# A change to a kernel

A Trainium2 kernel in Tile for eight cores. Each change is traced through the code before it is run; then its result is given, and at the end why.

## The inputs

From the reference program:

~~~python
kernel_name = 'mk_conv_seq_d1_conv_nhwc256_r2_4ada1e'
~~~

The reference program's inputs, by name, type and shape, before any split over the cores:

~~~text
x: bfloat16 [16, 32, 32, 128]
L0_conv_ln_gamma: bfloat16 [128]
L0_conv_ln_beta: bfloat16 [128]
L0_conv_mlp_w1: bfloat16 [32, 4]
L0_conv_mlp_b1: bfloat16 [32]
L0_conv_mlp_w2: bfloat16 [4, 32]
L0_conv_mlp_b2: bfloat16 [4]
L0_conv_in_w: bfloat16 [256, 128]
L0_conv_in_b: bfloat16 [256]
L0_conv_gru_wih_f: bfloat16 [384, 256]
L0_conv_gru_whh_f: bfloat16 [384, 128]
L0_conv_gru_bih_f: bfloat16 [384]
L0_conv_gru_bhh_f: bfloat16 [384]
L0_conv_gru_wih_b: bfloat16 [384, 256]
L0_conv_gru_whh_b: bfloat16 [384, 128]
L0_conv_gru_bih_b: bfloat16 [384]
L0_conv_gru_bhh_b: bfloat16 [384]
L0_conv_out_w: bfloat16 [128, 256]
L0_conv_out_b: bfloat16 [128]
~~~

## The kernel

This version passes the check below.

~~~python
import numpy as np
import ml_dtypes
import concourse.bass as bass
import concourse.tile as tile
from concourse import mybir
from concourse.libnrt import PhysicalAddress, get_dma_mask_from_physical, logical_to_physical_core_id
from contextlib import ExitStack
F32, BF16, F16, I32 = mybir.dt.float32, mybir.dt.bfloat16, mybir.dt.float16, mybir.dt.int32
AF = mybir.ActivationFunctionType
ALU = mybir.AluOpType
AX = mybir.AxisListType.X
L, K, NCH, G = 16, 24, 64, 2
NG = 68
ORDER = [8, 7, 9, 6, 10, 5, 11, 4, 12, 3, 13, 2, 14, 1, 15, 0]
def input_shard_spec():
    return {"x": (("core_a", "core_b", "hbm"), None, None, None)}
def _consts():
    p = np.arange(128)
    i, row, half = p // 64, (p % 64) // 2, p % 2
    srow = np.zeros((128, 32), np.float32)
    srow[p, row] = 1
    edge = np.zeros((128, 32), np.float32)
    for r in range(1, 31):
        edge[row == r + 1, r] = 1
        edge[row == r - 1, r] = -1
    mask = np.zeros((128, 2, 2, 16), np.float32)
    mask[p, i, half, :] = 1
    R = np.zeros((32, 34), np.float32)
    src = np.clip((np.arange(32, dtype=np.float32) + 0.5) * np.float32(34 / 32) - 0.5, 0, 33)
    i0 = np.floor(src).astype(int)
    i1 = np.minimum(i0 + 1, 33)
    w = src - i0
    R[np.arange(32), i0] += 1 - w
    R[np.arange(32), i1] += w
    P = np.zeros((34, 32), np.float32)
    P[np.arange(1, 33), np.arange(32)] = 1
    P[0, 1] = 1
    P[33, 30] = 1
    AT = np.zeros((128, 32), np.float32)
    AT[:32] = (R @ P).T
    wv = np.full(32, 3.0, np.float32)
    wv[[0, 31]] = 2
    W = np.zeros((128, 32), np.float32)
    W[:32] = np.outer(wv, wv) / 9.0 / 1024.0
    e127 = np.zeros((128, 128), np.float32)
    e127[0, 127] = 1
    pack = np.concatenate([srow, edge, mask.reshape(128, 64), AT, -AT, W], axis=1).astype(np.float32)
    idb = np.concatenate([np.eye(128), e127], axis=1).astype(ml_dtypes.bfloat16)
    return pack, idb
def kernel(tc, ins, outs):
    nc = tc.nc
    x, out = ins["x"], outs[0]
    P = lambda n: ins["L0_conv_" + n]
    pack, idb = _consts()
    packT = nc.inline_tensor(pack, name="c_pack")
    idbT = nc.inline_tensor(idb, name="c_idb")
    V, S, T, GP = nc.vector, nc.scalar, nc.tensor, nc.gpsimd
    PS = bass.MemoryType.PSUM
    fl = lambda ap: ap.rearrange("p a b -> p (a b)")
    with ExitStack() as es:
        per = es.enter_context(tc.tile_pool(name="per", bufs=1))
        wrk = es.enter_context(tc.tile_pool(name="wrk", bufs=3))
        S.preload_act_table(AF.Sqrt)
        xh = per.tile([128, 16, 128], BF16, name="xh")
        xsrc = x[:, :, :, :].flatten().rearrange("(p t c) -> p t c", p=128, t=16)
        nc.sync.dma_start(out=xh[:, 0:8, :], in_=xsrc[:, 0:8, :])
        nc.scalar.dma_start(out=xh[:, 8:16, :], in_=xsrc[:, 8:16, :])
        wih, whh = {}, {}
        for d in "fb":
            wih[d] = per.tile([128, 3, 256], BF16, name="wih" + d)
            whh[d] = per.tile([128, 3, 128], BF16, name="whh" + d)
        inw = per.tile([128, 2, 128], BF16, name="inw")
        oww = per.tile([128, 256], BF16, name="oww")
        idt = per.tile([128, 256], BF16, name="idt")
        nc.sync.dma_start(out=idt[:], in_=idbT[:, :])
        nc.scalar.dma_start(out=wih["f"][:], in_=P("gru_wih_f")[:, :].rearrange("(k p) d -> p k d", p=128))
        nc.sync.dma_start(out=wih["b"][:], in_=P("gru_wih_b")[:, :].rearrange("(k p) d -> p k d", p=128))
        nc.sync.dma_start(out=inw[:], in_=P("in_w")[:, :].rearrange("(k p) c -> p k c", p=128))
        nc.sync.dma_start(out=whh["f"][:], in_=P("gru_whh_f")[:, :].rearrange("(k p) d -> p k d", p=128))
        nc.sync.dma_start(out=whh["b"][:], in_=P("gru_whh_b")[:, :].rearrange("(k p) d -> p k d", p=128))
        nc.sync.dma_start(out=oww[:], in_=P("out_w")[:, :])
        identb, e127 = idt[:, 0:128], idt[0:1, 128:256]
        cp = per.tile([128, 224], F32, name="cp")
        gcol = per.tile([128, 1], BF16, name="gcol")
        gb = per.tile([128, 2, 128], BF16, name="gb")
        brow = {}
        with nc.allow_non_contiguous_dma(reason="small parameter rows"):
            GP.dma_start(out=gcol[:], in_=P("ln_gamma")[:].rearrange("(p k) -> p k", k=1))
            GP.dma_start(out=gb[:, 0, :], in_=P("ln_gamma")[:].partition_broadcast(128))
            GP.dma_start(out=cp[:], in_=packT[:, :])
            GP.dma_start(out=gb[:, 1, :], in_=P("ln_beta")[:].partition_broadcast(128))
            inb = per.tile([128, 2], BF16, name="inb")
            GP.dma_start(out=inb[:], in_=P("in_b")[:].rearrange("(k p) -> p k", p=128))
            for d in "fb":
                brow[d] = per.tile([1, 768], BF16, name="brow" + d)
                GP.dma_start(out=brow[d][:, 0:384], in_=P("gru_bih_" + d)[:].rearrange("(a k) -> a k", a=1))
                GP.dma_start(out=brow[d][:, 384:768], in_=P("gru_bhh_" + d)[:].rearrange("(a k) -> a k", a=1))
            w1 = per.tile([32, 32, 4], BF16, name="w1")
            GP.dma_start(out=w1[:].rearrange("p a b -> p (a b)"), in_=P("mlp_w1")[:, :].flatten().partition_broadcast(32))
            b1 = per.tile([1, 32], BF16, name="b1")
            GP.dma_start(out=b1[:], in_=P("mlp_b1")[:].rearrange("(a k) -> a k", a=1))
            w2 = per.tile([32, 4], BF16, name="w2")
            GP.dma_start(out=w2[:], in_=P("mlp_w2")[:, :].rearrange("a b -> b a"))
            b2 = per.tile([1, 4], BF16, name="b2")
            GP.dma_start(out=b2[:], in_=P("mlp_b2")[:].rearrange("(a k) -> a k", a=1))
            ob = per.tile([128, 128], BF16, name="ob")
            GP.dma_start(out=ob[:], in_=P("out_b")[:].partition_broadcast(128))
        srow, edge, msk = cp[:, 0:32], cp[:, 32:64], cp[:, 64:128].rearrange("p (a b) -> p a b", a=4)
        AT, nAT, Wt = cp[0:32, 128:160], cp[0:32, 160:192], cp[0:32, 192:224]
        WxT, WhT, WhN = {}, {}, {}
        for d in "fb":
            WxT[d] = per.tile([128, 512], F16, name="WxT" + d)
            WhT[d] = per.tile([128, 384], F16, name="WhT" + d)
            WhN[d] = per.tile([128, 256], F16, name="WhN" + d)
        WoT = per.tile([128, 2, 128], F16, name="WoT")
        ident16 = per.tile([128, 128], F16, name="ident16")
        ones = per.tile([1, 128], F32, name="ones")
        xT = per.tile([128, 16, G, NG], F16, name="xT")
        xTv = per.tile([128, 16, G, NG], F16, name="xTv")
        xnh = per.tile([128, 16, 128], F16, name="xnh")
        V.memset(xnh[:, :, 127:128], 1.0)
        V.memset(ones[:], 1.0)
        V.tensor_copy(ident16[:], identb)
        GP.memset(xT[:, :, :, 0:2], 0.0)
        GP.memset(xT[:, :, :, 66:68], 0.0)
        with tc.tile_pool(name="pp", bufs=3, space=PS) as pp, tc.tile_pool(name="pt", bufs=2, space=PS) as pt, tc.tile_pool(name="pg", bufs=2, space=PS) as pg:
            xr = per.tile([128, 16, 128], BF16, name="xr")
            gs_ps = pg.tile([128, 16, 1], F32, name="gs_ps", tag="pg")
            for b in range(4):
                ps = pt.tile([128, 4, 128], F32, name="psr", tag="pt")
                for j in range(4):
                    T.matmul(ps[:, j, :], xh[:, b * 4 + j, :], identb, start=True, stop=True)
                S.copy(xr[:, b * 4 : b * 4 + 4, :], ps[:])
            for t in range(16):
                T.matmul(gs_ps[:, t, :], xr[:, t, :], gcol[:], start=True, stop=True)
            st = per.tile([128, 16, 6], F32, name="st")
            mv = per.tile([128, 16, 2], F32, name="mv")
            for t in range(16):
                V.bn_stats(st[:, t, :], xh[:, t, :])
            for t in range(16):
                V.bn_aggr(mv[:, t, :], st[:, t, :])
            rstd = per.tile([128, 16], F32, name="rstd")
            V.tensor_scalar(rstd[:], mv[:, :, 1], 1e-5, None, ALU.add)
            sq = S.activation(rstd[:], rstd[:], AF.Sqrt)
            pl = S.preload_act_table(AF.Sigmoid)
            tc.add_manual_dep(pl.ins, sq.ins.name, mybir.DependencyInfo(mybir.DependencyClass.NoSync, mybir.DependencyReason.DATA), reason="table order")
            V.reciprocal(rstd[:], rstd[:])
            X = per.tile([128, 2, 128], F32, name="X")
            X16 = per.tile([128, 2, 128], F16, name="X16")
            xb2 = per.tile([128, 2], F32, name="xb2")
            junk = per.tile([128, 128], F32, name="junk")
            for k2 in range(2):
                V.tensor_tensor_reduce(junk[:], inw[:, k2, :], gb[:, 1, :], 1.0, 0.0, ALU.mult, ALU.add, xb2[:, k2 : k2 + 1])
                GP.tensor_tensor(X[:, k2, :], inw[:, k2, :], gb[:, 0, :], ALU.mult)
                GP.tensor_scalar(X16[:, k2, 0:127], X[:, k2, 0:127], X[:, k2, 127:128], None, ALU.subtract)
            V.tensor_tensor(X16[:, :, 127], xb2[:], inb[:], ALU.add)
            gsum = per.tile([128, 1], F32, name="gsum")
            V.tensor_reduce(gsum[:], gb[:, 0, :], AX, ALU.add)
            V.tensor_scalar(gsum[:], gsum[:], -1.0, None, ALU.mult)
            gray = per.tile([128, 16], F32, name="gray")
            V.scalar_tensor_tensor(gray[:], mv[:, :, 0], gsum[:], gs_ps[:, :, 0], ALU.mult, ALU.add)
            V.scalar_tensor_tensor(gray[:], gray[:], 1.0 / 128, rstd[:], ALU.mult, ALU.mult)
            gx = per.tile([128, 4, 16], F32, name="gx")
            V.tensor_tensor(gx[:], msk, gray[:].rearrange("p (a b) -> p a b", a=1).to_broadcast([128, 4, 16]), ALU.mult)
            gxi = gx[:].rearrange("p (i h) t -> p i (h t)", i=2)
            dgx = per.tile([128, 2, 32], F32, name="dgx")
            GP.memset(dgx[:], 0.0)
            V.tensor_tensor(dgx[:, :, 1:31], gxi[:, :, 2:32], gxi[:, :, 0:30], ALU.subtract)
            D_ps = pg.tile([32, 2, 2, 32], F32, name="D_ps", tag="pg")
            for i in range(2):
                T.matmul(D_ps[:, 1, i, :], gxi[:, i, :], edge, start=True, stop=True)
            T.matmul(D_ps[:, 0, :, :], srow, dgx[:], start=True, stop=True)
            D = per.tile([32, 2, 2, 32], F32, name="D")
            S.activation(D[:], D_ps[:], AF.Abs)
            G_ps = pg.tile([32, 6, 32], F32, name="G_ps", tag="pg")
            T.matmul(G_ps[:, 0:2, :], AT, D[:, 0, :, :], start=True, stop=True)
            for i in range(2):
                T.matmul(G_ps[:, 2 + i, :], D[:, 1, i, :], AT, start=True, stop=True)
            for i in range(2):
                T.matmul(G_ps[:, 4 + i, :], AT, D[:, 0, i, :], start=True, stop=False)
                T.matmul(G_ps[:, 4 + i, :], D[:, 1, i, :], nAT, start=False, stop=True)
            Gw = per.tile([32, 6, 32], F32, name="Gw")
            V.tensor_tensor(Gw[:], G_ps[:], Wt.rearrange("p (a b) -> p a b", a=1).to_broadcast([32, 6, 32]), ALU.mult)
            Ssc = per.tile([32, 6], F32, name="Ssc")
            V.tensor_reduce(Ssc[:], Gw[:], AX, ALU.add, apply_absolute_value=True)
            w1c = per.tile([32, 3, 32], F32, name="w1c")
            V.scalar_tensor_tensor(w1c[:, 0, :], w1[:, :, 2], 0.5, w1[:, :, 0], ALU.mult, ALU.add)
            V.scalar_tensor_tensor(w1c[:, 1, :], w1[:, :, 2], 0.5, w1[:, :, 1], ALU.mult, ALU.add)
            V.tensor_copy(w1c[:, 2, :], w1[:, :, 3])
            b1f = per.tile([1, 32], F32, name="b1f")
            V.tensor_copy(b1f[:], b1[:])
            w2d = per.tile([32, 2, 3], F32, name="w2d")
            b2d = per.tile([1, 2, 3], F32, name="b2d")
            for i in range(2):
                for q, j in enumerate((0, 2, 3)):
                    V.tensor_tensor(w2d[:, i, q : q + 1], w2[:, 1:2], w2[:, j : j + 1], ALU.subtract)
                    V.tensor_tensor(b2d[:, i, q : q + 1], b2[:, 1:2], b2[:, j : j + 1], ALU.subtract)
            o32 = per.tile([32, 128], F32, name="o32")
            V.memset(o32[:], 1.0)
            h1_ps = pg.tile([32, G], F32, name="h1_ps", tag="pg")
            T.matmul(h1_ps[:], b1f[:], ones[:, 0:2], start=True, stop=False)
            for q in range(3):
                T.matmul(h1_ps[:], w1c[:, q, :], Ssc[:, 2 * q : 2 * q + 2], start=False, stop=(q == 2))
            h1e = per.tile([32, G, 3], F32, name="h1e")
            V.scalar_tensor_tensor(h1e[:], h1_ps[:].rearrange("p (a b) -> p a b", b=1).to_broadcast([32, 2, 3]), 0.0, w2d[:], ALU.max, ALU.mult)
            lg_ps = pg.tile([128, G, 3], F32, name="lg_ps", tag="pg")
            T.matmul(lg_ps[:], ones[:], b2d[:], start=True, stop=False)
            T.matmul(lg_ps[:], o32[:], h1e[:], start=False, stop=True)
            lgt = per.tile([128, G], F32, name="lgt")
            lgm = per.tile([128, G], F32, name="lgm")
            flag = per.tile([128, G], I32, name="flag")
            V.tensor_scalar(lgt[:], lg_ps[:, :, 0], 0.0, None, ALU.is_gt)
            V.tensor_reduce(lgm[:], lg_ps[:, :, 1:3], AX, ALU.min)
            V.scalar_tensor_tensor(flag[:], lgm[:], 0.0, lgt[:], ALU.is_ge, ALU.mult)
            def after(inst, first, d):
                if d == "b":
                    tc.add_manual_dep(inst.ins, first.ins.name, mybir.DependencyInfo(mybir.DependencyClass.NoSync, mybir.DependencyReason.DATA), reason="order")
            for di, d in enumerate("fb"):
                wT = per.tile([128, 2, 384], F16, name="wT" + d)
                for k2 in range(2):
                    ps = pp.tile([128, 512], F32, name="ps", tag="pp")
                    for k3 in range(3):
                        T.matmul(ps[:, k3 * 128 : k3 * 128 + 128], wih[d][:, k3, k2 * 128 : k2 * 128 + 128], identb, start=True, stop=True)
                    after(S.copy(wT[:, k2, :], ps[:, 0:384]), sq, d)
                ps = pp.tile([128, 512], F32, name="ps", tag="pp")
                for k3 in range(3):
                    T.matmul(ps[:, k3 * 128 : k3 * 128 + 128], whh[d][:, k3, :], identb, start=True, stop=True)
                T.matmul(ps[:, 384:512], oww[:, di * 128 : di * 128 + 128], identb, start=True, stop=True)
                after(S.copy(WhT[d][:], ps[:, 0:384]), sq, d)
                S.copy(WoT[:, di, :], ps[:, 384:512])
                GP.tensor_scalar(WhN[d][:, 0:128], WhT[d][:, 0:128], -1.0, None, ALU.mult)
                GP.tensor_scalar(WhN[d][:, 128:256], WhT[d][:, 256:384], -1.0, None, ALU.mult)
                ps = pp.tile([128, 512], F32, name="ps", tag="pp")
                br = brow[d]
                T.matmul(ps[:, 0:384], e127, br[:, 0:384], start=True, stop=False)
                T.matmul(ps[:, 0:256], e127, br[:, 384:640], start=False, stop=False)
                T.matmul(ps[:, 384:512], e127, br[:, 640:768], start=False, stop=False)
                T.matmul(ps[:, 0:384], X16[:, 0, :], wT[:, 0, :], start=False, stop=False)
                T.matmul(ps[:, 0:384], X16[:, 1, :], wT[:, 1, :], start=False, stop=True)
                S.copy(WxT[d][:], ps[:])
            nmr = per.tile([128, 16], F32, name="nmr")
            V.scalar_tensor_tensor(nmr[:], mv[:, :, 0], -1.0, rstd[:], ALU.mult, ALU.mult)
            for t in range(16):
                e = 0 if t % 5 == 4 else 1
                if e == 0:
                    S.activation(xnh[:, t, 0:127], xh[:, t, 0:127], AF.Identity, bias=nmr[:, t : t + 1], scale=rstd[:, t : t + 1])
                else:
                    (V if e == 1 else GP).tensor_scalar(xnh[:, t, 0:127], xh[:, t, 0:127], mv[:, t, 0:1], rstd[:, t : t + 1], ALU.subtract, ALU.mult)
            for b in range(4):
                ps = pt.tile([128, 4, 2, 2, 16, 2], F32, name="psx", tag="pt")
                for j in range(4):
                    T.matmul(ps[:, j, :, :, :, :], xnh[:, b * 4 + j, :], ident16[:], start=True, stop=True)
                S.copy(xT[:, b * 4 : b * 4 + 4, :, 2:66], ps[:].rearrange("p a i r l h -> p a i (r l h)"))
                for i in range(2):
                    dst = xTv[:, :, i, 2:66].rearrange("p l (h a r) -> p a r l h", h=2, a=16)[:, b * 4 : b * 4 + 4]
                    V.tensor_copy(dst, ps[:, :, i])
        def select(t):
            for i in range(2):
                V.copy_predicated(
                    xT[:, t, i, 2:66].bitcast(I32), flag[:, i : i + 1].to_broadcast([128, 32]), xTv[:, t, i, 2:66].bitcast(I32)
                )
        def send(pc, j0):
            for arm in tc.SwitchCoreId([mybir.EngineType.Pool, mybir.EngineType.SP], n=128):
                rank = arm.logical % 8
                me = logical_to_physical_core_id(arm.logical, arm.node_id_4, trn_type="TRN2")
                dst = logical_to_physical_core_id(arm.logical - rank, arm.node_id_4, trn_type="TRN2")
                mask = get_dma_mask_from_physical(me, dst)
                pa = PhysicalAddress.from_phys(dst, node_id=arm.node_id_4)
                cc.remote_dma(
                    epc[pc][:, rank, :], ypc[pc][:].rearrange("p a b -> p (a b)"), remote_sem=cc.sems[pc],
                    pid=pa.pnc, routing_id=pa.rid, dma_engine_mask=mask,
                )
                if rank == 0:
                    inc = sum(
                        bin(get_dma_mask_from_physical(logical_to_physical_core_id(arm.logical + r, arm.node_id_4, trn_type="TRN2"), dst)).count("1")
                        for r in range(8)
                    )
                    cc.wait_inc(cc.sems[pc], inc, acquire=[epc[pc][:]])
                    e = epc[pc][:].rearrange("p r (t c) -> p r t c", t=4)
                    nc.sync.dma_start(out=orow[:, :, 14 - j0 : 16 - j0, :], in_=e[:, :, 0:2, :])
                    nc.sync.dma_start(out=orow[:, :, j0 : j0 + 2, :], in_=e[:, :, 2:4, :])
        H = {d: per.tile([128, 16, G, NCH], F16, name="H" + d) for d in "fb"}
        ypc = [per.tile([128, 4, 128], BF16, name="ypc%d" % q) for q in range(4)]
        epc = [per.tile([128, 8, 512], BF16, name="epc%d" % q) for q in range(4)]
        xb = per.tile([128, 16, 128], F32, name="xb")
        for t in range(16):
            GP.tensor_tensor(xb[:, t, :], xh[:, t, :], ob[:], ALU.add)
        orow = out[:, :, :, :].flatten().rearrange("(r p t c) -> p r t c", r=8, p=128, t=16)
        cc = es.enter_context(tc.collective(replica_groups=[list(range(8))], shared_outs=[e[:] for e in epc], sems=4))
        hp, qp, up = {}, {}, {}
        with tc.tile_pool(name="pa", bufs=1, space=PS) as pa, tc.tile_pool(name="po", bufs=1, space=PS) as po:
            for k in range(K + L):
                if k < 8:
                    for t in ORDER[2 * k + 0 : 2 * k + 2]:
                        select(t)
                for d in "fb":
                    o = k - K
                    blk, t = divmod(o, 16) if d == "f" else (-(o // 16), 15 - o % 16)
                    xs = xT[:, t, :, 2 + blk : 66 + blk]
                    R = pa.tile([128, 128], F32, name="R" + d)
                    Z = pa.tile([128, 128], F32, name="Z")
                    N = pa.tile([128, 128], F32, name="N" + d)
                    HN = pa.tile([128, 128], F32, name="HN" + d)
                    T.matmul(R[:], WxT[d][:, 0:128], xs, start=True, stop=(k == 0))
                    if k > 1:
                        T.matmul(R[:], WhN[d][:, 0:128], qp[d][:], start=False, stop=False)
                    if k > 0:
                        T.matmul(R[:], WhT[d][:, 0:128], up[d][:], start=False, stop=True)
                    T.matmul(HN[:], WxT[d][:, 384:512], xs, start=True, stop=(k == 0))
                    if k > 1:
                        T.matmul(HN[:], WhN[d][:, 128:256], qp[d][:], start=False, stop=False)
                    if k > 0:
                        T.matmul(HN[:], WhT[d][:, 256:384], up[d][:], start=False, stop=True)
                    T.matmul(Z[:], WxT[d][:, 128:256], xs, start=True, stop=(k == 0))
                    if k > 0:
                        T.matmul(Z[:], WhT[d][:, 128:256], hp[d], start=False, stop=True)
                    T.matmul(N[:], WxT[d][:, 256:384], xs, start=True, stop=False)
                    r = wrk.tile([128, 128], F16, name="r" + d)
                    z1 = wrk.tile([128, 128], F16, name="z1" + d)
                    n = wrk.tile([128, 128], F16, name="n" + d)
                    tt = wrk.tile([128, 128], F16, name="tt" + d)
                    S.activation(r[:], R[:], AF.Sigmoid)
                    V.tensor_tensor(tt[:], HN[:], r[:], ALU.mult)
                    S.activation(z1[:], Z[:], AF.Sigmoid, scale=-1.0)
                    T.matmul(N[:], ident16[:], tt[:], start=False, stop=True)
                    S.activation(n[:], N[:], AF.Tanh)
                    if k >= K:
                        hn = fl(H[d][:, t, :, :])
                    else:
                        hn = wrk.tile([128, 128], F16, name="h" + d)[:]
                    if k > 0:
                        q = wrk.tile([128, 128], F16, name="q" + d)
                        V.scalar_tensor_tensor(q[:], z1[:], 1.0, hp[d], ALU.subtract, ALU.mult)
                        u = wrk.tile([128, 128], F16, name="u" + d)
                        V.tensor_tensor(u[:], z1[:], n[:], ALU.mult)
                        V.tensor_tensor(hn, u[:], q[:], ALU.subtract)
                        qp[d], up[d] = q, u
                    else:
                        V.tensor_tensor(hn, z1[:], n[:], ALU.mult)
                        up[d] = hn
                    hp[d] = hn
                if k >= K + 8:
                    j = k - K
                    pc = (j - 8) // 2
                    j0 = 8 + 2 * pc
                    for t in (j, 15 - j):
                        py = po.tile([128, 128], F32, name="py")
                        T.matmul(py[:], fl(H["f"][:, t, :, :]), WoT[:, 0, :], start=True, stop=False)
                        T.matmul(py[:], fl(H["b"][:, t, :, :]), WoT[:, 1, :], start=False, stop=True)
                        ix = 2 + t - j0 if t >= 8 else t - (14 - j0)
                        if j < 14:
                            yf = wrk.tile([128, 128], F32, name="yf")
                            S.copy(yf[:], py[:])
                            GP.tensor_tensor(ypc[pc][:, ix, :], yf[:], xb[:, t, :], ALU.add)
                        else:
                            V.tensor_tensor(ypc[pc][:, ix, :], py[:], xb[:, t, :], ALU.add)
                    if j == j0 + 1:
                        send(pc, j0)
~~~

## The check

Each version is built for the chip and then run in the instruction-level simulator with its race detector on. The run must end, and the outputs must be finite and agree with the reference within bounds. A version can fail by a data race, a semaphore race, a deadlock, NaN or inf, wrong values, a read of memory that it has not written, or a refusal by the build. The simulator fills memory that was never written with NaN and refuses most reads of bytes that still belong to an earlier tile. Tile gives a tile its slot at its first write; tiles of one tag take their slots in the order in which the code first writes them, while other ready work may be reordered; a deadlock over slots is found when the kernel is built. The race detector takes semaphore waits and drains, with what follows from them, as order. Queue order serves between TensorE's matmuls and transposes, except in the row-tile case below; on another engine it does not order a compute instruction's write after an earlier compute instruction's read, whatever the distance. It also counts as data races, when nothing orders them, two engines on one PSUM bank and 32-partition quadrant, reads included; two matmuls from different row tiles of one tiling mode into one bank and quadrant; and two Pool instructions in which different Q7 cores both read or both write the same 16 partitions, the cores being counted from each operand's start partition. A wait on an engine's compute instruction covers its earlier compute instructions. Most reads of SBUF or PSUM bytes last written under another tensor's name are refused, padding included.

## Change 1, to the kernel above

~~~diff
--- before.py
+++ after.py
@@ -11,7 +11,9 @@
 AX = mybir.AxisListType.X
 L, K, NCH, G = 16, 24, 64, 2
 NG = 68
-ORDER = [8, 7, 9, 6, 10, 5, 11, 4, 12, 3, 13, 2, 14, 1, 15, 0]
+ORDER = [8, 15, 9, 14, 10, 13, 11, 12, 0, 7, 1, 6, 2, 5, 3, 4]
+NC = {"f": 64, "b": 65}
+PIECES = {5: (0, [2, 3, 4, 5]), 7: (1, [0, 1, 6, 7]), 13: (2, [10, 11, 12, 13]), 15: (3, [8, 9, 14, 15])}
 def input_shard_spec():
     return {"x": (("core_a", "core_b", "hbm"), None, None, None)}
 def _consts():
@@ -259,7 +261,7 @@
                 V.copy_predicated(
                     xT[:, t, i, 2:66].bitcast(I32), flag[:, i : i + 1].to_broadcast([128, 32]), xTv[:, t, i, 2:66].bitcast(I32)
                 )
-        def send(pc, j0):
+        def send(pc, ts):
             for arm in tc.SwitchCoreId([mybir.EngineType.Pool, mybir.EngineType.SP], n=128):
                 rank = arm.logical % 8
                 me = logical_to_physical_core_id(arm.logical, arm.node_id_4, trn_type="TRN2")
@@ -277,9 +279,13 @@
                     )
                     cc.wait_inc(cc.sems[pc], inc, acquire=[epc[pc][:]])
                     e = epc[pc][:].rearrange("p r (t c) -> p r t c", t=4)
-                    nc.sync.dma_start(out=orow[:, :, 14 - j0 : 16 - j0, :], in_=e[:, :, 0:2, :])
-                    nc.sync.dma_start(out=orow[:, :, j0 : j0 + 2, :], in_=e[:, :, 2:4, :])
-        H = {d: per.tile([128, 16, G, NCH], F16, name="H" + d) for d in "fb"}
+                    if ts[3] == ts[0] + 3:
+                        for r4 in (0, 4):
+                            nc.sync.dma_start(out=orow[:, r4 : r4 + 4, ts[0] : ts[0] + 4, :], in_=e[:, r4 : r4 + 4, :, :])
+                    else:
+                        for q in (0, 2):
+                            nc.sync.dma_start(out=orow[:, :, ts[q] : ts[q] + 2, :], in_=e[:, :, q : q + 2, :])
+        H = {d: per.tile([128, 16, G, NC[d]], F16, name="H" + d) for d in "fb"}
         ypc = [per.tile([128, 4, 128], BF16, name="ypc%d" % q) for q in range(4)]
         epc = [per.tile([128, 8, 512], BF16, name="epc%d" % q) for q in range(4)]
         xb = per.tile([128, 16, 128], F32, name="xb")
@@ -295,12 +301,14 @@
                         select(t)
                 for d in "fb":
                     o = k - K
-                    blk, t = divmod(o, 16) if d == "f" else (-(o // 16), 15 - o % 16)
-                    xs = xT[:, t, :, 2 + blk : 66 + blk]
-                    R = pa.tile([128, 128], F32, name="R" + d)
-                    Z = pa.tile([128, 128], F32, name="Z")
-                    N = pa.tile([128, 128], F32, name="N" + d)
-                    HN = pa.tile([128, 128], F32, name="HN" + d)
+                    nd = 2 * NC[d]
+                    blk, t = divmod(o if d == "f" else 7 - o, 16)
+                    c0 = 2 + blk
+                    xs = xT[:, t, :, c0 : c0 + NC[d]]
+                    R = pa.tile([128, nd], F32, name="R" + d)
+                    Z = pa.tile([128, 130], F32, name="Z")[:, 0:nd]
+                    N = pa.tile([128, nd], F32, name="N" + d)
+                    HN = pa.tile([128, nd], F32, name="HN" + d)
                     T.matmul(R[:], WxT[d][:, 0:128], xs, start=True, stop=(k == 0))
                     if k > 1:
                         T.matmul(R[:], WhN[d][:, 0:128], qp[d][:], start=False, stop=False)
@@ -311,27 +319,27 @@
                         T.matmul(HN[:], WhN[d][:, 128:256], qp[d][:], start=False, stop=False)
                     if k > 0:
                         T.matmul(HN[:], WhT[d][:, 256:384], up[d][:], start=False, stop=True)
-                    T.matmul(Z[:], WxT[d][:, 128:256], xs, start=True, stop=(k == 0))
+                    T.matmul(Z, WxT[d][:, 128:256], xs, start=True, stop=(k == 0))
                     if k > 0:
-                        T.matmul(Z[:], WhT[d][:, 128:256], hp[d], start=False, stop=True)
+                        T.matmul(Z, WhT[d][:, 128:256], hp[d], start=False, stop=True)
                     T.matmul(N[:], WxT[d][:, 256:384], xs, start=True, stop=False)
-                    r = wrk.tile([128, 128], F16, name="r" + d)
-                    z1 = wrk.tile([128, 128], F16, name="z1" + d)
-                    n = wrk.tile([128, 128], F16, name="n" + d)
-                    tt = wrk.tile([128, 128], F16, name="tt" + d)
+                    r = wrk.tile([128, nd], F16, name="r" + d)
+                    z1 = wrk.tile([128, nd], F16, name="z1" + d)
+                    n = wrk.tile([128, nd], F16, name="n" + d)
+                    tt = wrk.tile([128, nd], F16, name="tt" + d)
                     S.activation(r[:], R[:], AF.Sigmoid)
                     V.tensor_tensor(tt[:], HN[:], r[:], ALU.mult)
-                    S.activation(z1[:], Z[:], AF.Sigmoid, scale=-1.0)
+                    S.activation(z1[:], Z, AF.Sigmoid, scale=-1.0)
                     T.matmul(N[:], ident16[:], tt[:], start=False, stop=True)
                     S.activation(n[:], N[:], AF.Tanh)
                     if k >= K:
                         hn = fl(H[d][:, t, :, :])
                     else:
-                        hn = wrk.tile([128, 128], F16, name="h" + d)[:]
+                        hn = wrk.tile([128, nd], F16, name="h" + d)[:]
                     if k > 0:
-                        q = wrk.tile([128, 128], F16, name="q" + d)
+                        q = wrk.tile([128, nd], F16, name="q" + d)
                         V.scalar_tensor_tensor(q[:], z1[:], 1.0, hp[d], ALU.subtract, ALU.mult)
-                        u = wrk.tile([128, 128], F16, name="u" + d)
+                        u = wrk.tile([128, nd], F16, name="u" + d)
                         V.tensor_tensor(u[:], z1[:], n[:], ALU.mult)
                         V.tensor_tensor(hn, u[:], q[:], ALU.subtract)
                         qp[d], up[d] = q, u
@@ -339,20 +347,21 @@
                         V.tensor_tensor(hn, z1[:], n[:], ALU.mult)
                         up[d] = hn
                     hp[d] = hn
-                if k >= K + 8:
-                    j = k - K
-                    pc = (j - 8) // 2
-                    j0 = 8 + 2 * pc
-                    for t in (j, 15 - j):
+                j = k - K
+                if j in (4, 5, 6, 7, 12, 13, 14, 15):
+                    pc, ts = PIECES[j | 1 if j != 14 else 15]
+                    e = {4: (3, 4), 5: (2, 5), 6: (1, 6), 7: (0, 7), 12: (11, 12), 13: (10, 13), 14: (9, 14), 15: (8, 15)}[j]
+                    for t in e:
+                        cb = 1 if t >= 8 else 0
                         py = po.tile([128, 128], F32, name="py")
                         T.matmul(py[:], fl(H["f"][:, t, :, :]), WoT[:, 0, :], start=True, stop=False)
-                        T.matmul(py[:], fl(H["b"][:, t, :, :]), WoT[:, 1, :], start=False, stop=True)
-                        ix = 2 + t - j0 if t >= 8 else t - (14 - j0)
+                        T.matmul(py[:], H["b"][:, t, :, cb : cb + 64], WoT[:, 1, :], start=False, stop=True)
+                        ix = ts.index(t)
                         if j < 14:
                             yf = wrk.tile([128, 128], F32, name="yf")
                             S.copy(yf[:], py[:])
                             GP.tensor_tensor(ypc[pc][:, ix, :], yf[:], xb[:, t, :], ALU.add)
                         else:
                             V.tensor_tensor(ypc[pc][:, ix, :], py[:], xb[:, t, :], ALU.add)
-                    if j == j0 + 1:
-                        send(pc, j0)
+                    if j in PIECES:
+                        send(pc, ts)
~~~

### Trace

1. The diff, hunk by hunk.
 - Header: new `ORDER`, new `NC = {"f": 64, "b": 65}`, new `PIECES`, which maps a finishing trip to (piece, positions).
 - `send`: takes `ts` instead of `j0`; the output DMAs from `epc` into `orow` are indexed by `ts`.
 - `H["b"]` becomes [128, 16, 2, 65].
 - Loop head: `nd` is 128 or 130; `blk, t` for "b" comes from `divmod(7 - o, 16)`; `R`, `N`, `HN` become `nd` wide, and `Z` is a 130-wide tile sliced to `nd`.
 - Work tiles `r, z1, n, tt, h, q, u` become `nd` wide.
 - Projection: moved to j in 4..7 and 12..15, with the "b" operand `H["b"][:, t, :, cb : cb + 64]`.

2. Which columns do the chains read? For "f": k=0 gives o=-24, divmod = (-2, 8), c0=0, columns 0:64. At o=-16: (-1, 0), columns 1:65. At o=0: (0, 0), columns 2:66. This is unchanged.
 For "b": o=-24 gives divmod(31,16) = (1, 15), c0=3, columns 3:68. At o=-9: (1, 0). At o=-8: (0, 15), c0=2, columns 2:67. At o=0: (0, 7). At o=7: (0, 0). At o=8: divmod(-1,16) = (-1, 15), c0=1, columns 1:66. At o=15: (-1, 8). The top column is 67 and NG=68, so no access leaves the tile. Columns 0:2 and 66:68 come from `GP.memset(xT...)`, and 2:66 from the `S.copy` into `xT`, so every byte read has been written.

3. Is "b" still the right recurrence? Chain c at o=0..7 handles chunk c, t=7..0. Before that it ran chunk c+1, t=15..0 (16 steps), and chunk c, t=15..8 (8 steps): 24 warm steps, equal to K. At o=8..15 it handles chunk c-1, t=15..8, which follows t=0 of chunk c in reverse time, with 32 or more warm steps. So for t<8 chunk i is in column i, and for t>=8 in column i+1. `cb = 1 if t >= 8 else 0` selects exactly those 64 columns.

4. What do the border chains hold? Chain 64 reads chunks 65 and 64, both zero pads, then chunk 63. In a pad the bias row is zero too, since `xnh[:, :, 127:128]` is 1 only for real columns. There n = tanh(0) = 0 and h stays 0, the exact start state at the end of the sequence. Chain 63 likewise has 16 zero steps and then its real data. Chain 0 at o>=8 reads column 1, a zero pad; its result is finite and lies in column 0, which `cb=1` skips. Values agree with the earlier scheme.

5. Is each `select(t)` ahead of its first read in program order? At k=0 the reads are t=8 and 15, and ORDER[0:2] is 8, 15. At k=1: 9, 14, selected. k=2: 10, 13. k=3: 11, 12. At k=4..7 "f" reads 12..15 and "b" 11..8, all selected already, while 0,7,1,6,2,5,3,4 are being selected. At k=8 the reads are t=0 and t=7, selected at k=4. The sixteen entries are all distinct. `if k < 8` runs them all.

6. Is H complete when projected? j=4 takes (3, 4): "f" has t=0..4; "b" wrote t=4 at o=3 and t=3 at o=4. j=7 takes (0, 7): "f" wrote 7 at o=7, "b" wrote 0 at o=7 and 7 at o=0. j=12 takes (11, 12): "b" wrote 12 at o=11 and 11 at o=12. j=15 takes (8, 15): "b" wrote 15 at o=8 and 8 at o=15. The projection stands after the `for d` loop of the same trip, so each read follows its write in the trace.

7. Piece lookup: j=4,5 index 5; 6,7 index 7; 12,13 index 13; 14 takes 15; 15|1 is 15. `ts.index(t)` for j=4,5 fills 1,2,0,3; for j=6,7 fills 1,2,0,3 of [0,1,6,7]; the last two pieces fill in the same way. All four rows of each `ypc` are written before `if j in PIECES`.

8. Output DMAs. For [2,3,4,5] and [10,11,12,13], two DMAs over r 0:4 and 4:8 write t 2:6 and 10:14. For [0,1,6,7], q=0 writes t 0:2 from rows 0:2 and q=2 writes t 6:8 from rows 2:4. For [8,9,14,15]: 8:10 and 14:16. Every t is written once, and shapes match ([128,4,4,128], [128,8,2,128]). `epc[pc]` and `cc.sems[pc]` are each used once per piece with the same `wait_inc`, so no increment gains a second meaning.

9. Can the earlier sends block the later trips? The first send now stands at j=5. Rank 0 waits there for arrivals from all ranks; the others send piece 0 without waiting for those arrivals. Later Pool adds on rank 0 run after the wait ends. No cycle arises across cores.

10. PSUM and slots. Rb, Nb, HNb and Z at 130 fp32 are 520 bytes, inside a 2 KiB bank; seven tags plus `py` make eight banks, as before. Each tile is written and read over `nd` columns only, so the two spare Z columns in an "f" trip are never touched. Z alternates f, b as before, and its reader `S.activation(z1[:], Z, ...)` waits only on matmuls already issued. `wrk` grows by 4 bytes per "b" tile before padding.

11. Operand rules. A 130-column moving operand is under 512. `fl(H[d][:, t, :, :])` merges whole rows of 65, hence stays contiguous. Is `H["b"][:, t, :, cb : cb + 64]` legal as stationary operand? It is [128, 2, 64] with steps 65 and 1: 128 weights, partitions from dim 0 stepping one row. The Trainium skill's SBUF page gives an operand a start address and step/count pairs, which fits two free dims, and F16 at an odd column keeps element alignment. Its tensor-engine page ties Fast Weight Load to a column step in a range; it does not say what happens with a two-level step. Nothing printed refuses it, and the order (i, chunk) matches the flattened "f" operand.

12. Weighing: indices, column shift, selection order, piece rows and bank count all close. The riskiest new access is the two-level stationary read of `H["b"]`; its 128 columns are written by `V.tensor_tensor(hn, u[:], q[:], ALU.subtract)` and chosen by `cb`. The forecast is a pass, with a refusal over that operand as the leftover risk.

Verdict before the run: it passes the check (chance of passing: 80 in 100).

### Result

The version was refused by the build.

~~~text
AssertionError: matmul: the stationary operand (lhsT) lowers to [[2080, 128], [65, 2], [1, 64]], which must be a [K, M] pattern with exactly one free dimension (got 3 dims including the partition dim); slice or rearrange lhsT so its free dims merge (the compiler back end: "RHS AP can only have one free dimension")
~~~

## Trying a fix

The message names the stationary operand of a matmul, lowered to [[2080, 128], [65, 2], [1, 64]]. The row step is 16 * 2 * 65 = 2080, so this is `H["b"][:, t, :, cb : cb + 64]` in the projection. Taking 64 of 65 columns leaves a gap between the two values of G, and the two free dims cannot merge into one of 128. The width 65 in `NC` and that slice set the fault off; step 11 took the pattern for legal. The gap is needed, since the slice drops the border chain. A repair must hand the matmul the same 128 columns, in the order (i, chunk), without a gap. A copy into a dense `hb` tile does this and leaves `H["b"]` whole for the recurrence. The other printed stationary operands have one free dim; `xs` is a moving operand.

~~~diff
--- before.py
+++ after.py
@@ -356,5 +356,7 @@
                         py = po.tile([128, 128], F32, name="py")
                         T.matmul(py[:], fl(H["f"][:, t, :, :]), WoT[:, 0, :], start=True, stop=False)
-                        T.matmul(py[:], H["b"][:, t, :, cb : cb + 64], WoT[:, 1, :], start=False, stop=True)
+                        hb = wrk.tile([128, G, NCH], F16, name="hb")
+                        V.tensor_copy(hb[:], H["b"][:, t, :, cb : cb + 64])
+                        T.matmul(py[:], fl(hb[:]), WoT[:, 1, :], start=False, stop=True)
                         ix = ts.index(t)
                         if j < 14:
~~~

The dense tile `hb` merges to one free dim of 128, and its order matches the "f" operand, so both products add into the same rows of `py`. The copy stays in SBUF, adds no PSUM bank and costs three slots of 256 bytes. Tile orders it after the write of `H["b"]` and before the matmul. What remains is a second fault that the early refusal hid, most likely in the 65-wide access patterns or the earlier sends. Chance of passing: 86 in 100.

The patched version passed the check.

The run confirms that the dense `hb` copy satisfies the build and that values and order pass the check; the patched version was not run on a chip. The patch cures the fault for the check and keeps the 65 columns, the order and the pieces. It gives up a direct read of `H["b"]`: each of the sixteen projections now has a `V.tensor_copy` to wait for, on the queue that also serves the recurrence. The text before the run said that a repair must hand the matmul all 128 columns without a gap, which is stricter than the message: it also names slicing, and `H["b"][:, t, i, cb : cb + 64]` for one `i` has one free dimension.

## Why change 1 failed

The rule that decides the case comes from the message: a stationary operand must have exactly one free dimension. Two free levels merge only where the outer step equals the inner count times the inner step. Before the change `fl(H["b"][:, t, :, :])` took whole rows with `NCH = 64`, so the levels merged; the "f" operand still does.

On a chip. The build refuses this version, so no program exists and nothing reaches a chip.

The trace in hindsight. Step 11 went wrong. It picked the right operand, wrote its steps as 65 and 1, and then accepted it from the general encoding, a start address with step/count pairs. That encoding was taken to cover the stationary place too, and "Nothing printed refuses it" argued from the absence of a rule. Step 12 did keep a refusal over that operand as the leftover risk.

The printed code held a warning: the "f" line flattens with `fl(...)`, and the other stationary slices, such as `xnh[:, b * 4 + j, :]` and `WhT[d][:, 0:128]`, have one free run. Operands with several free dims, such as `xs`, stand in the moving place.

Step 9 has a smaller error: `cc.wait_inc` by default holds no engine. Rank 0's later accesses to the buffers in `acquire=[epc[pc][:]]` wait; its Pool adds are not held by that call.

To carry over. When a tensor gains a padding column and a slice of it becomes a matmul's stationary operand, write out its step/count pairs and check that all free dims merge into one; a moving operand with several free dims is no precedent.
